# A change to a kernel

A Trainium2 kernel in raw Bass. Each change is traced through the code before it is run; then its result is given, and at the end why.

## The inputs

From the reference program:

~~~python
kernel_name = 'mk_cond_resid_d2_seqx_r8_5a005d'
~~~

The reference program's inputs, by name, type and shape:

~~~text
x: float32 [16, 128, 256]
cond_2048: float32 [16, 256]
L0_cond_W_ih: float32 [256, 768]
L0_cond_W_hh: float32 [256, 768]
L0_cond_b_ih: float32 [768]
L0_cond_b_hh: float32 [768]
L1_cond_ada_w: float32 [256, 1536]
L1_cond_ada_b: float32 [1536]
L1_cond_qkv_w: float32 [256, 6144]
L1_cond_qkv_b: float32 [6144]
L1_cond_out_w: float32 [2048, 256]
L1_cond_out_b: float32 [256]
L1_cond_ffn_w1: float32 [256, 1024]
L1_cond_ffn_b1: float32 [1024]
L1_cond_ffn_w2: float32 [1024, 256]
L1_cond_ffn_b2: float32 [256]
~~~

## The kernel

This version passes the check below. Parts that the changes do not touch are left out, as marked.

~~~python
import concourse.bass as bass
from concourse import mybir
from contextlib import ExitStack
import math
P = 128
B, T, D = 16, 128, 256
KD = D // P
GATES = 3 * D
GM = GATES // P
H, DH = 16, 128
INNER = H * DH
MLP = 4 * D
FM = MLP // P
ADA = 6 * D // P
QUAD = 4
NG = B // QUAD
N = QUAD * T
BS = 8
NBL = T // BS
GB = KD * B
assert BS * B == P
EPS = 1e-6
SCALE = DH ** -0.5
WCOLS = (3 * INNER * KD + H * D + KD * MLP + FM * D)
PB = 4
PC = WCOLS // (NBL * PB)
assert PC * PB * NBL == WCOLS
# ... lines 28 to 36 stand in the diff
AHEAD_PIECES = -(-2 * NA * KD * DH // PC)
LAG = 3
TILES = NG * FM
HALF = N // 2
ROWS_AT, BACK_AT = 13, 17
FORWARD, BACK, HIGH = {5: 0, 6: 1}, {10: 0, 11: 1}, {12: 0, 13: 1}
ROW_TILES = {2: (0, 0), 3: (0, 1), 4: (1, 0), 5: (1, 1)}
# ... lines 44 to 49 stand in the diff
B1 = BO + KD
B2 = B1 + FM
NB = B2 + KD
SH1, SC1, G1, SH2, SC2, G2 = (i * KD for i in range(6))
def build(nc, x, cols_in, gate_rows, W_ih, W_hh, ada_a, ada_r, ada_b, weights, out):
# ... lines 55 to 57 left out
    with ctx:
        def sb(name, shape, dt=f32, scope=ctx):
            return scope.enter_context(nc.sbuf_tensor(name, shape, dt))
# ... lines 61 to 70 left out
        xr = sb("xr", [P, KD, NBL, B * BS])
        y_hi = sb("y_hi", [P, KD, B, T], f16)
        y_lo = sb("y_lo", [P, KD, B, T], f16)
        qk_hi = sb("qk_hi", [P, NA, 2, B, T], f16)
        qk_lo = sb("qk_lo", [P, NA, 2, B, T], f16)
# ... lines 76 to 92 left out
        x32 = sb("x32", [P, 4, KD, P], f32, gru)
        xb_hi = sb("xb_hi", [P, 2, KD, P], f16, gru)
        xb_lo = sb("xb_lo", [P, 2, KD, P], f16, gru)
        hs = sb("hs", [P, 2, BS, GB, 2], f32, gru)
# ... lines 97 to 114 left out
        part = sb("part", [P, 3, QUAD])
# ... lines 116 to 120 left out
        nat0 = sb("nat0", [P, QUAD, D])
# ... lines 122 to 124 left out
        qT_lo = sb("qT_lo", [P, N], f16)
        kT_hi = sb("kT_hi", [P, N], f16)
        kT_lo = sb("kT_lo", [P, N], f16)
        v_hi = sb("v_hi", [P, 3, N], f16)
        v_lo = sb("v_lo", [P, 3, N], f16)
        pT_hi = sb("pT_hi", [P, QUAD, T], f16)
        pT_lo = sb("pT_lo", [P, QUAD, T], f16)
        aT_hi = sb("aT_hi", [P, 2, N], f16)
        aT_lo = sb("aT_lo", [P, 2, N], f16)
        prob = sb("prob", [P, QUAD, T])
        p_hi = sb("p_hi", [P, N], f16)
        p_lo = sb("p_lo", [P, N], f16)
        mx = sb("mx", [P, QUAD])
        nmx = sb("nmx", [P, QUAD])
        den = sb("den", [P, QUAD])
        rden = sb("rden", [P, QUAD])
        gated = sb("gated", [P, KD, QUAD, T])
        hf = sb("hf", [P, 2, N])
        hid_hi = sb("hid_hi", [P, 2, N], f16)
        hid_lo = sb("hid_lo", [P, 2, N], f16)
        bank = [ctx.enter_context(nc.psum_tensor(f"bank{i}", [P, 512], f32)) for i in range(8)]
        wih32, whh32 = (w32[:, i * KD * GATES:(i + 1) * KD * GATES].rearrange("p (k c) -> p k c", k=KD) for i in range(2))
        adar = w32[:, 0:KD * 4 * D].rearrange("p (k c) -> p k c", k=KD)
        bT = small[:, 0:NB]
        cond_row = small[:, NB:NB + GB]
        condT = cond_row.rearrange("p (k b) -> p k b", k=KD)
        condR = small[:, NB + GB:NB + GB + GB * BS].rearrange("p (k r) -> p k r", k=KD)
        AT_O = KD * 3 * INNER
        AT_1 = AT_O + H * D
        AT_2 = AT_1 + KD * MLP
        wq_hi, wq_lo = (w[:, 0:AT_O].rearrange("p (n k c) -> p n k c", k=KD, c=DH) for w in (w_hi, w_lo))
# ... lines 156 to 170 left out
        (r_mm, hn_mm, z_mm, r_ok, z_ok, n_ok, npre_ok, u_ok, hhi_ok, h32_ok, hlo_ok) = sems(
            "r_mm hn_mm z_mm r_ok z_ok n_ok npre_ok u_ok hhi_ok h32_ok hlo_ok")
        xt_hi, xt_lo, xp_lo, qk_mm, qk_h, qk_l = sems("xt_hi xt_lo xp_lo qk_mm qk_h qk_l")
        xr_ok, lb_T, lb_st, lb_ag, lb_ve, lb_r, lb_a, lb_b, lb_B, lb_hi, lb_lo = sems(
# ... lines 175 to 185 left out
        halves = (slice(0, GATES // 2), slice(GATES // 2, GATES))
        r_bank, z_bank, n_bank = (bank[0], bank[3]), (bank[1], bank[6]), (bank[2], bank[7])
        r_cols, z_cols = ([ps[:, 0:BS * GB].rearrange("p (t j) -> p t j", t=BS) for ps in pair]
                          for pair in (r_bank, z_bank))
        n_cols = [ps[:, :].rearrange("p (t j s) -> p t j s", t=BS, s=2) for ps in n_bank]
# ... lines 191 to 199 stand in the diff
            return bank[4 if t == 2 else t % 2]
        def by_block(ap):
            return ap.rearrange("p j (n t) -> p j n t", t=BS)
        @block.sync
        def _(sp):
            def load_x(n):
                sp.dma_start(x32[:, n % 4, :, :], x[n, :, :, :]).then_inc(x_in[n % 4], 16)
            def load_pieces(r):
                sp.dma_start(stage[:, r % 2, :], weights[:, r * PB * PC:(r + 1) * PB * PC]).then_inc(stage_in[r % 2], 16)
            sp.dma_start(grow[:, :], gate_rows).then_inc(grow_in, 16)
            load_x(0)
            sp.dma_start(small[:, :], cols_in).then_inc(small_in, 16)
            sp.wait_ge(whh_in[0], 16)
            load_x(1)
            sp.wait_ge(whh_in[1], 16)
            sp.dma_start(adaw[:, :, :], ada_a).then_inc(adaw_in, 16)
            sp.dma_start(adab[:, :], ada_b[0:2 * D].unsqueeze(0).broadcast_to([P, 2 * D])).then_inc(adaw_in, 16)
            load_pieces(0)
            load_x(2)
            for r in range(NBL - 1):
                if r > 0:
                    sp.wait_ge(piece_lo, r * PB)
# ... lines 222 to 228 stand in the diff
                    sp.wait_ge(whh_l, 2 * KD)
                    sp.dma_start(adar, ada_r).then_inc(rest_in, 16)
            def turn(d):
                for half_ok, src, dst in ((p_h, p_hi, pT_hi), (p_l, p_lo, pT_lo)):
                    sp.wait_ge(half_ok, d + 1)
                    if d > 0:
                        sp.wait_ge(a_mm, d)
                    sp.dma_start_transpose(dst[:, :, :], src[:, :]).then_inc(p_turn, 16)
            for d in range(HEADS):
                turn(d)
            for g in range(NG - 1):
                sp.wait_ge(f_out, g * QUAD + QUAD)
                quad = slice(g * QUAD, (g + 1) * QUAD)
                sp.dma_start(out[:, :, quad, :], xr2[:, :, quad, :]).then_inc(y_out, 16)
            for j in range(QUAD):
                sp.wait_ge(f_out, (NG - 1) * QUAD + j + 1)
                b = (NG - 1) * QUAD + j
                sp.dma_start(out[:, :, b, :], xr2[:, :, b, :]).then_inc(y_out, 16)
            sp.wait_ge(y_out, 16 * (NG - 1 + QUAD))
        @block.gpsimd
        def _(pool):
# ... lines 250 to 256 left out
            add, sub, gtt = ALU.add, ALU.subtract, nc.gpsimd.tensor_tensor
            gtt(sel[:, :], ident[0:GK, 0:2 * GM], ident[0:GK, 32:32 + 2 * GM], add).then_inc(sel_ok, 1)
            pool.wait_ge(sel_ok, 1)
            gtt(selrz[:, :], sel[:, 0:4], sel[:, GM:GM + 4], add).then_inc(selrz_ok, 1)
# ... lines 261 to 265 left out
            nc.gpsimd.tensor_copy(pick[:, 0:2 * GB].rearrange("p (m b) -> p m b", b=B),
                                  selrz[:, :].unsqueeze(2).broadcast_to([GK, 4, B])).then_inc(pick_ok, 1)
# ... lines 268 to 276 left out
            def x_low(n):
                pool.wait_ge(xt_hi, n + 1)
                gtt(xb_lo[:, n % 2, :, :], x32[:, n % 4, :, :], xb_hi[:, n % 2, :, :], sub).then_inc(xp_lo, 1)
# ... lines 280 to 293 left out
            pool.wait_ge(lb_lo, NBL)
# ... lines 295 to 299 left out
            def norm_low(g):
                pool.wait_ge(ln_hi, 2 * g + 2)
                quad = slice(g * QUAD, (g + 1) * QUAD)
                gtt(y_lo[:, :, quad, :].rearrange("p k j t -> p j k t"), yf[:, :, :, :],
                    y_hi[:, :, quad, :].rearrange("p k j t -> p j k t"), sub).then_inc(ln_lo, 1)
            def sum_rest(g):
                quad = slice(g * QUAD, (g + 1) * QUAD)
                pool.wait_ge(o_res, KD * (g + 1))
                for k in range(KD):
                    gtt(xr_v[:, k, quad, :, :], xr_v[:, k, quad, :, :],
                        by_block(gb2[:, k, quad].unsqueeze(2).broadcast_to([P, QUAD, T])), add).then_inc(rest_a, 1)
# ... lines 311 to 322 left out
        def _(pe):
            def product(ps, w, a, start, stop):
                mm = nc.tensor.matmul
                mm(ps, w[0], a[0], start=start, stop=False, skip_group_check=True)
                mm(ps, w[1], a[0], start=False, stop=False, skip_group_check=True)
                return mm(ps, w[0], a[1], start=False, stop=stop, skip_group_check=True)
            def x_bias(n):
                for ps, at, width in ((r_bank, 0, GB), (z_bank, GB, GB), (n_bank, 2 * GB, 2 * GB)):
                    nc.tensor.matmul(ps[n % 2][:, 0:BS * width], gpair[:, :],
                                     pick[:, at:at + width].unsqueeze(1).broadcast_to([GK, BS, width]), start=True,
                                     stop=False, skip_group_check=True)
            def gate_cols(n, m):
                c = slice(m % 2 * B, (m % 2 + 1) * B)
                return (r_cols[n % 2][:, :, c], z_cols[n % 2][:, :, c], n_cols[n % 2][:, :, c, 1])[m // 2]
            def x_products(n, order):
                for m, k, i in order:
                    w, a = ((wih_hi, xb_hi), (wih_lo, xb_hi), (wih_hi, xb_lo))[i]
# ... lines 340 to 346 stand in the diff
            def rows_back(n):
                pe.wait_ge(lb_b, n + 1)
# ... lines 349 to 351 left out
            def row_modulation(half, k):
                mm = nc.tensor.matmul(bank[5 - half][:, 0:D], condR[:, k, :],
# ... lines 354 to 356 left out
            def modulation(m):
                for k in range(KD):
                    mm = nc.tensor.matmul(bank[4][:, m * B:(m + 1) * B], adar[:, k, (m - G1) * P:(m - G1 + 1) * P],
# ... lines 360 to 372 left out
            early, middle, last = slice(0, T - 2 * BS), slice(T - 2 * BS, T - BS), slice(T - BS, T)
            def tall_parts(order, which, t):
                n = SLOTS.index((which, WHOLE[0]))
                ps = bank[which][:, :].rearrange("p (j t) -> p j t", j=QUAD)[:, :, t]
                for k, i in order:
                    w, y = ((wq_hi, y_hi), (wq_lo, y_hi), (wq_hi, y_lo))[i]
# ... lines 379 to 398 stand in the diff
                def high(m0, part=slice(None)):
                    for m, k, half in rows[part]:
                        w = slice((m0 + m) * P, (m0 + m + 1) * P)
                        nc.tensor.matmul(out(m0 + m), half[:, k, w], h_hi[:, k * B:(k + 1) * B, 1], start=False,
                                         stop=False, skip_group_check=True)
                def low(m0):
                    for m in range(2):
                        for k in range(KD):
                            mm = nc.tensor.matmul(out(m0 + m), whh_hi[:, k, (m0 + m) * P:(m0 + m + 1) * P],
                                                  h_lo[:, k * B:(k + 1) * B], start=False, stop=k == KD - 1,
                                                  skip_group_check=True)
                    return mm
                def out(m):
                    c = slice(m % 2 * B, (m % 2 + 1) * B)
# ... lines 413 to 416 left out
                high(2, slice(0, 2))
                pe.wait_ge(hlo_ok, t1)
                low(0).then_inc(r_mm, 1)
                low(4).then_inc(hn_mm, 1)
# ... lines 421 to 427 stand in the diff
                    gru_step(r, s)
                    if s == 0 and r > 0:
# ... lines 430 to 432 left out
                    elif s == 5 and r > 0:
                        rows_back(r - 1)
                    if r < NBL - 1:
# ... lines 436 to 438 left out
                                pe.wait_ge(xp_lo, r)
                        elif s == 2 and r == 0:
# ... lines 441 to 482 stand in the diff
                for j in range(QUAD):
                    for k in range(KD):
                        at = (j % 2 * KD + k) * P
                        mm = nc.tensor.transpose(bank[6 + j // 2][:, at:at + P], xr2[:, k, g * QUAD + j, :], ident[:, :])
                    if j % 2:
                        mm.then_inc(ln_T, 1)
            def norm_back(g):
                pe.wait_ge(ln_xn, 2 * g + 2)
                for j in range(QUAD):
                    for k in range(KD):
                        at = (j % 2 * KD + k) * P
                        mm = nc.tensor.transpose(bank[6 + j // 2][:, at:at + P], xn[:, j, k * P:(k + 1) * P], ident[:, :])
# ... lines 495 to 506 left out
            def pair_back(g, pair):
# ... lines 508 to 512 left out
                for i in range(2 * KD):
                    k = i % KD
                    mm = nc.tensor.transpose(bank[4][:, i * P:(i + 1) * P], xn[:, 2 * pair + i // KD, k * P:(k + 1) * P],
                                             ident[:, :])
                mm.then_inc(ln_B, 1)
            def project_out(d):
# ... lines 519 to 525 stand in the diff
                    w = slice(head * D + k * P, head * D + (k + 1) * P)
                    mm = product(bank[6 + k][:, :], (wo_hi[:, w], wo_lo[:, w]), (aT_hi[:, d % 2, :], aT_lo[:, d % 2, :]),
                                 head == 0, head == H - 1)
                if head == H - 1:
                    mm.then_inc(o_mm, 1)
            def tall(d, which, free, ready):
                g, head = d // H, d % H
                pe.wait_ge(free, whole_before(d))
                w = SLOTS.index((which, head))
                for k in range(KD):
                    mm = product(bank[which][:, :], (wq_hi[:, w, k, :], wq_lo[:, w, k, :]),
                                 (y_hi[:, k, g * QUAD:(g + 1) * QUAD, :], y_lo[:, k, g * QUAD:(g + 1) * QUAD, :]),
# ... lines 538 to 543 left out
            def values(d):
# ... lines 545 to 547 left out
                w = SLOTS.index((2, head))
                for j in range(QUAD):
                    for k in range(KD):
                        mm = product(bank[2][:, j * DH:(j + 1) * DH],
                                     (y_hi[:, k, g * QUAD + j, :], y_lo[:, k, g * QUAD + j, :]),
                                     (wq_hi[:, w, k, :], wq_lo[:, w, k, :]), j == 0 and k == 0, k == KD - 1)
                mm.then_inc(v_mm, 1)
            def scores(d):
                g, head = d // H, d % H
                if head not in AHEAD:
# ... lines 558 to 564 stand in the diff
                    c = slice(j * T, (j + 1) * T)
                    if head in AHEAD:
                        e, b = AHEAD.index(head), g * QUAD + j
                        q, k = (tuple(half[:, e, part, b, :] for half in (qk_hi, qk_lo)) for part in range(2))
                    else:
                        q, k = (qT_hi[:, c], qT_lo[:, c]), (kT_hi[:, c], kT_lo[:, c])
                    mm = product(bank[3][:, c], q, k, j == 0, True)
                mm.then_inc(s_mm, 1)
            def attend(d):
# ... lines 574 to 576 left out
                for j in range(QUAD):
                    c = slice(j * T, (j + 1) * T)
# ... lines 579 to 619 left out
            for d in range(HEADS):
# ... lines 621 to 626 left out
                if i in AHEAD:
# ... lines 628 to 630 left out
                if i not in AHEAD:
# ... lines 632 to 636 left out
                if g > 0 and i in BACK:
                    pair_back(g - 1, BACK[i])
                if d == 0:
# ... lines 640 to 647 stand in the diff
                elif (d + 1) % H not in AHEAD:
                    queries(d + 1)
                if late:
# ... lines 651 to 676 left out
        def _(act):
            copy, ident_f = ACT.Copy, ACT.Identity
# ... lines 679 to 681 left out
            def x_high(n):
                act.wait_ge(x_in[n % 4], (n // 4 + 1) * 16)
                nc.scalar.activation(xb_hi[:, n % 2, :, :], x32[:, n % 4, :, :], copy).then_inc(xt_hi, 1)
            def y_high(n):
                act.wait_ge(lb_B, n + 1)
                nc.scalar.activation(y_hi[:, :, :, n * BS:(n + 1) * BS],
                                     back_ps.rearrange("p k (b t) -> p k b t", b=B), copy).then_inc(lb_hi, 1)
            def piece_high(j):
                r, i = j // PB, j % PB
                if i == 0:
# ... lines 692 to 703 stand in the diff
            def gate_high(hi, full, landed, done, k):
                act.wait_ge(landed[k], 16)
                for c in halves:
# ... lines 707 to 712 left out
            for r in range(NBL):
                for s in range(BS):
                    t1 = r * BS + (s + 1)
# ... lines 716 to 724 left out
                    if s == 1 and r < NBL - 2:
                        x_high(r + 2)
                    elif s in (2, 4, 6, 7):
# ... lines 728 to 743 stand in the diff
                b = slice(g * QUAD + 2 * half, g * QUAD + 2 * half + 2)
                nc.scalar.activation(y_hi[:, :, b, :].rearrange("p k j t -> p j k t"), yf[:, two, :, :], copy
                                     ).then_inc(ln_hi, 1)
            def gate_out(g, k, seqs=range(QUAD)):
                act.wait_ge(o_mm, g + 1)
                for j in seqs:
                    b = g * QUAD + j
                    op = nc.scalar.activation(gated[:, k, j, :], bank[6 + k][:, j * T:(j + 1) * T], ident_f,
                                              bias=gbo[:, k, b:b + 1], scale=ada[:, G1 + k, b:b + 1])
                if seqs[-1] == QUAD - 1:
                    op.then_inc(o_gated, 1)
            def norm_copy(g, pair):
                act.wait_ge(ln_T, 2 * g + pair + 1)
                nc.scalar.activation(nat0[:, 2 * pair:2 * pair + 2, :], bank[4][:, :].rearrange("p (j d) -> p j d", j=2),
# ... lines 758 to 763 left out
            def softmax(d):
# ... lines 765 to 767 left out
                for j in range(QUAD):
                    op = nc.scalar.activation(prob[:, j, :], bank[3][:, j * T:(j + 1) * T], ACT.Exp,
                                              bias=nmx[:, j:j + 1], scale=SCALE, accum_out=den[:, j:j + 1])
                op.then_inc(s_exp, 1)
            def query_high(d):
                act.wait_ge(q_mm, whole_before(d) + 1)
                act.wait_ge(s_mm, d)
                nc.scalar.activation(qT_hi[:, :], bank[0][:, :], ident_f,
                                     bias=bT[:, BQ + d % H:BQ + d % H + 1]).then_inc(q_h, 1)
            def key_high(d):
                act.wait_ge(k_mm, whole_before(d) + 1)
                nc.scalar.activation(kT_hi[:, :], bank[1][:, :], ident_f,
                                     bias=bT[:, BQ + H + d % H:BQ + H + d % H + 1]).then_inc(k_h, 1)
            def value_high(d):
                act.wait_ge(v_mm, d + 1)
                nc.scalar.activation(v_hi[:, d % 3, :], bank[2][:, :], copy).then_inc(v_h, 1)
            def attend_high(d):
                act.wait_ge(a_mm, d + 1)
                nc.scalar.activation(aT_hi[:, d % 2, :], bank[5][:, :], ident_f,
                                     bias=bT[:, BV + d % H:BV + d % H + 1]).then_inc(a_h, 1)
            def feed_forward(t, parts=(slice(0, N),)):
# ... lines 789 to 793 left out
                for i, c in enumerate(parts):
                    nc.scalar.activation(hf[:, a, c], up_bank(t)[:, c], ACT.Gelu,
                                         bias=bT[:, B1 + t % FM:B1 + t % FM + 1]).then_inc(f_gelu, 1)
                    act.wait_ge(f_gelu, t + i + 1)
                    nc.scalar.activation(hid_hi[:, a, c], hf[:, a, c], copy).then_inc(f_hi, 1)
            for d in range(HEADS):
                g, i = d // H, d % H
                if i not in AHEAD:
# ... lines 802 to 804 left out
                if i not in AHEAD:
                    key_high(d)
                if g > 0 and i == LAG:
                    gate_out(g - 1, 1)
# ... lines 809 to 816 stand in the diff
                    gate_out(g - 1, 0)
                if g > 0 and i in FORWARD:
# ... lines 819 to 836 left out
        def _(dve):
            tt, ts, stt = nc.vector.tensor_tensor, nc.vector.tensor_scalar, nc.vector.scalar_tensor_tensor
# ... lines 839 to 849 left out
            tt(gpair[32:GK, :], grow[32:GK, :], ghi[32:GK, :], ALU.subtract).then_inc(gpair_ok, 1)
            def gate_low(lo, full, hi, high, done, k):
                for i, c in enumerate(halves):
                    dve.wait_ge(high, 2 * k + i + 1)
                    tt(lo[:, k, c], full[:, k, c], hi[:, k, c], ALU.subtract).then_inc(done, 1)
            def x_low(n):
                dve.wait_ge(xt_hi, n + 1)
                tt(xb_lo[:, n % 2, :, :], x32[:, n % 4, :, :], xb_hi[:, n % 2, :, :], ALU.subtract).then_inc(xt_lo, 1)
# ... lines 858 to 861 left out
            copy(hs[:, 1, BS - 1, :, 1], cond_row).then_inc(state_ok, 1)
            copy(h_hi[:, :, 1], cond_row).then_inc(hhi_ok, 1)
            dve.wait_ge(state_ok, 1)
            dve.wait_ge(hhi_ok, 1)
# ... lines 866 to 876 stand in the diff
            def rows_var(n):
                dve.wait_ge(lb_st, n + 1)
# ... lines 879 to 881 left out
            def rows_scale(n):
                dve.wait_ge(lb_ag, n + 1)
                dve.wait_ge(rows_ok, 2)
                stt(ra[:, :], row_ps, mvb[:, 0:1], scale_rows[:, :], ALU.subtract, ALU.mult).then_inc(lb_a, 1)
            def rows_shift(n):
                dve.wait_ge(lb_a, n + 1)
                dve.wait_ge(lb_r, n + 1)
                stt(rb[:, :], ra[:, :], rsb[:, :], shift_rows[:, :], ALU.mult, ALU.add).then_inc(lb_b, 1)
            def y_low(n):
                dve.wait_ge(lb_hi, n + 1)
                at = slice(n * BS, (n + 1) * BS)
                tt(y_lo[:, :, :, at], back_ps.rearrange("p k (b t) -> p k b t", b=B), y_hi[:, :, :, at],
                   ALU.subtract).then_inc(lb_lo, 1)
            def row_modulation(half):
                dve.wait_ge(rows_mm, half + 1)
                if half == 0:
                    tt(shift_rows[:, :], bank[5][:, 0:D], adab[:, 0:D], ALU.add).then_inc(rows_ok, 1)
                else:
                    stt(scale_rows[:, :], bank[4][:, 0:D], 1.0, adab[:, D:2 * D], ALU.add, ALU.add
                        ).then_inc(rows_ok, 1)
            def modulation_sums():
                dve.wait_ge(ada_mm, 1)
                tt(ada[:, G1:ADA, :], bank[4][:, G1 * B:ADA * B].rearrange("p (m b) -> p m b", b=B),
                   bT[:, BA + G1:BA + ADA].unsqueeze(2).broadcast_to([P, ADA - G1, B]), ALU.add).then_inc(ada_add, 1)
            def modulation_gates():
                dve.wait_ge(ada_add, 1)
                nc.vector.tensor_scalar_add(ada[:, SC2:SC2 + KD, :], ada[:, SC2:SC2 + KD, :], 1.0).then_inc(ada_ok, 1)
# ... lines 909 to 921 stand in the diff
            for r in range(NBL):
                for s in range(BS):
                    t1 = r * BS + (s + 1)
                    dve.wait_ge(r_ok, t1)
                    dve.wait_ge(hn_mm, t1)
                    nc.vector.tensor_tensor_scan(npre[:, :, :].rearrange("p j s -> p (j s)"),
                                                 zr[:, :, :].rearrange("p j s -> p (j s)"),
                                                 n_bank[r % 2][:, s * 2 * GB:(s + 1) * 2 * GB], 0.0,
                                                 ALU.mult, ALU.add).then_inc(npre_ok, 1)
                    dve.wait_ge(z_ok, t1)
                    before = hs[:, 1 - r % 2, BS - 1, :, 1] if s == 0 else hs[:, r % 2, s - 1, :, 1]
                    tt(nu[:, :, 1], zg[:, :], before, ALU.mult).then_inc(u_ok, 1)
                    dve.wait_ge(u_ok, t1)
                    dve.wait_ge(n_ok, t1)
                    gates = (zz[:, :, :].rearrange("p j s -> p (j s)"), nu[:, :, :].rearrange("p j s -> p (j s)"),
                             0.0, ALU.mult, ALU.add)
                    nc.vector.tensor_tensor_scan(h_hi[:, :, :].rearrange("p j s -> p (j s)"), *gates
                                                 ).then_inc(hhi_ok, 1)
                    nc.vector.tensor_tensor_scan(hs[:, r % 2, s, :, :].rearrange("p j s -> p (j s)"), *gates
                                                 ).then_inc(h32_ok, 1)
                    dve.wait_ge(h32_ok, t1)
                    tt(h_lo[:, :], hs[:, r % 2, s, :, 1], h_hi[:, :, 1], ALU.subtract).then_inc(hlo_ok, 1)
                    if r > 0 and s in row_work:
# ... lines 945 to 971 stand in the diff
                if g < NG - 1:
                    dve.wait_ge(ln_nat, 2 * g + pair + 1)
                else:
# ... lines 975 to 977 left out
            def norm_var(g):
                dve.wait_ge(ln_st, g * QUAD + QUAD)
                even_mean, even_m2, odd_mean, odd_m2 = (st6[:, :, i] for i in (1, 2, 4, 5))
                tt(part[:, 0, :], even_mean, odd_mean, ALU.add).then_inc(ln_ag, 1)
                tt(part[:, 1, :], even_mean, odd_mean, ALU.subtract).then_inc(ln_ag, 1)
                tt(part[:, 2, :], even_m2, odd_m2, ALU.add).then_inc(ln_ag, 1)
                dve.wait_ge(ln_ag, g * 6 + 3)
                ts(mean[:, :], part[:, 0, :], 0.5, None, ALU.mult).then_inc(ln_ag, 1)
                stt(msq[:, :], part[:, 1, :], 0.25, part[:, 1, :], ALU.mult, ALU.mult).then_inc(ln_ag, 1)
                ts(mvar[:, :], part[:, 2, :], 1.0 / D, EPS, ALU.mult, ALU.add).then_inc(ln_ag, 1)
                dve.wait_ge(ln_ag, g * 6 + 6)
                tt(veps[:, :], msq[:, :], mvar[:, :], ALU.add).then_inc(ln_ve, 1)
# ... lines 990 to 1012 left out
            def value_low(d):
                dve.wait_ge(v_h, d + 1)
                tt(v_lo[:, d % 3, :], bank[2][:, :], v_hi[:, d % 3, :], ALU.subtract).then_inc(v_l, 1)
            def prob_low(d):
                dve.wait_ge(p_h, d + 1)
                tt(p_lo[:, :], flat_prob, p_hi[:, :], ALU.subtract).then_inc(p_l, 1)
# ... lines 1019 to 1024 left out
            def query_low(d):
                dve.wait_ge(q_h, whole_before(d) + 1)
                stt(qT_lo[:, :], bank[0][:, :], bT[:, BQ + d % H:BQ + d % H + 1], qT_hi[:, :], ALU.add,
                    ALU.subtract).then_inc(q_l, 1)
            def key_low(d):
                dve.wait_ge(k_h, whole_before(d) + 1)
                stt(kT_lo[:, :], bank[1][:, :], bT[:, BQ + H + d % H:BQ + H + d % H + 1], kT_hi[:, :], ALU.add,
                    ALU.subtract).then_inc(k_l, 1)
            def attend_low(d):
                dve.wait_ge(a_h, d + 1)
                stt(aT_lo[:, d % 2, :], bank[5][:, :], bT[:, BV + d % H:BV + d % H + 1], aT_hi[:, d % 2, :], ALU.add,
                    ALU.subtract).then_inc(a_l, 1)
# ... lines 1037 to 1041 left out
            def feed_forward(t, parts=(slice(0, N),)):
                for i, c in enumerate(parts):
                    dve.wait_ge(f_hi, t + i + 1)
                    tt(hid_lo[:, t % 2, c], hf[:, t % 2, c], hid_hi[:, t % 2, c], ALU.subtract).then_inc(f_lo, 1)
# ... lines 1046 to 1059 left out
            for d in range(HEADS):
# ... lines 1061 to 1077 left out
                    softmax(d - 1)
                if i not in AHEAD:
                    key_low(d)
# ... lines 1081 to 1088 stand in the diff
                    residual(g - 1, 0)
            score_max(HEADS - 1)
            softmax(HEADS - 1)
# ... lines 1092 to 1117 left out
def kernel(**inputs):
# ... lines 1119 to 1135 left out
    weights = [_np.stack([qkv[:, :, which, head] for which, head in SLOTS], axis=1).reshape(P, -1)]
    weights += [by_partition(a[n]).reshape(P, -1) for n in ("out_w", "ffn_w1", "ffn_w2")]
    host = {
        "x": a["x"].reshape(B, NBL, BS, KD, P).transpose(1, 4, 3, 2, 0).reshape(NBL, P, KD, P),
# ... lines 1140 to 1142 left out
        "W_hh": by_partition(a["W_hh"]),
        "ada_a": ada_cols[:, :, :2 * D],
        "ada_r": ada_cols[:, :, 2 * D:],
        "ada_b": a["ada_b"],
        "weights": _np.concatenate(weights, axis=1),
    }
    nc = _bacc.Bacc("TRN2", target_bir_lowering=False, num_devices=1)
    arrays, args = {}, []
    for name, value in host.items():
        v = _np.ascontiguousarray(value)
        arrays[f"in_{name}"] = v
        args.append(nc.dram_tensor(f"in_{name}", v.shape, mybir.dt.from_np(v.dtype), kind="ExternalInput").ap())
    args.append(nc.dram_tensor("out", (P, KD, B, T), mybir.dt.float32, kind="ExternalOutput").ap())
# ... lines 1156 to 1158 left out
    return _np.ascontiguousarray(y.transpose(2, 3, 1, 0).reshape(B, T, D))
~~~

## The check

Each version is built for the chip and then run in the instruction-level simulator with its race detector on. The run must end, and the outputs must be finite and agree with the reference within bounds. A version can fail by a data race, a semaphore race, a deadlock, NaN or inf, wrong values, a read of memory that it has not written, or a refusal by the build. The simulator fills memory that was never written with NaN and refuses most reads of bytes that still belong to an earlier tile.

## Change 1, to the kernel above

~~~diff
--- before.py
+++ after.py
@@ -28,9 +28,10 @@
 GK = 32 + 2 * GM
 QKV_PIECES = -(-3 * INNER * KD // PC)
 HEADS = NG * H
-AHEAD = (0, 14)
+AHEAD = (0, 8, 14)
 NA = len(AHEAD)
-ITEMS = NA * NBL
+ITEMS = [(e, n, 1) for n in range(NBL - 2) for e in range(NA)] + [(0, NBL - 2, 1), (0, NBL - 1, 1)]
+ITEMS += [(e, NBL - 2, 2) for e in range(1, NA)]
 WHOLE = [d for d in range(HEADS) if d % H not in AHEAD]
 SLOTS = [(which, head) for head in AHEAD for which in range(2)]
 SLOTS += [(which, head) for which in range(3) for head in range(H) if (which, head) not in SLOTS]
@@ -44,6 +45,9 @@
 ADA_AT = 3
 STATS, CENTRE, MODULATE = {6: 0, 7: 1}, {9: 0, 10: 1}, {11: 0, 12: 1}
 VAR = 8
+AHEAD_PLACE = {0: (0, (0, 1)), 2: (1, (0,)), 3: (1, (1,)), 5: (2, (0, 1))}
+AHEAD_HIGH = {0: 0, 3: 1, 5: 2}
+AHEAD_LOW = {0: (0, (0,)), 1: (0, (1,)), 4: (1, (0, 1)), 6: (2, (0, 1))}
 BI, BH, BA, BQ = 0, GM, 2 * GM, 2 * GM + ADA
 BV = BQ + 2 * H
 BO = BQ + 3 * H
@@ -191,9 +195,11 @@
         row_ps, back_ps = bank[5][:, 0:D], bank[5][:, D:2 * D].rearrange("p (k c) -> p k c", k=KD)
         xr_v = xr[:, :, :, :].rearrange("p k n (b t) -> p k b n t", b=B)
         flat_prob = prob[:, :, :].rearrange("p j t -> p (j t)")
-        def ahead_bank(e, n, part):
-            ps = bank[4] if n < NBL - 1 else bank[6 + e]
-            return ps[:, 2 * P + part * P:2 * P + (part + 1) * P].rearrange("p (b t) -> p b t", b=B)
+        def ahead_place(item, part):
+            e, n, blocks = ITEMS[item]
+            ps, width = bank[4 if n < NBL - 2 else (4, 7, 4)[e] if (e, n) != (0, NBL - 1) else 6], blocks * BS * B
+            at = slice((4 - 2 * blocks) * P + part * width, (4 - 2 * blocks) * P + (part + 1) * width)
+            return ps[:, at].rearrange("p (b t) -> p b t", b=B), slice(n * BS, (n + blocks) * BS)
         def whole_before(d):
             return sum(w < d for w in WHOLE)
         def up_bank(t):
@@ -222,7 +228,7 @@
                 load_pieces(r + 1)
                 if r + 3 < NBL:
                     if r > 0:
-                        sp.wait_ge(xr_ok, 2 * r)
+                        sp.wait_ge(xr_ok, r)
                     load_x(r + 3)
                 if r == 2:
                     sp.wait_ge(wih_l, 2 * KD)
@@ -340,7 +346,7 @@
                     nc.tensor.matmul(gate_cols(n, m), w[:, k, m * P:(m + 1) * P], a[:, n % 2, k, :], start=False,
                                      stop=False, skip_group_check=True)
             def rows_T(n):
-                pe.wait_ge(xr_ok, 2 * (n + 1))
+                pe.wait_ge(xr_ok, n + 1)
                 for k in range(KD):
                     mm = nc.tensor.transpose(row_ps[:, k * P:(k + 1) * P], xr[:, k, n, :], ident[:, :])
                 mm.then_inc(lb_T, 1)
@@ -379,20 +385,22 @@
                     mm = nc.tensor.matmul(ps, w[:, n, k, :], y[:, k, 0:QUAD, t], start=t.start == 0 and (k, i) == (0, 0),
                                           stop=(k, i) == (KD - 1, 2), skip_group_check=True)
                 return mm
-            def ahead(e, n, part):
-                if part == 0:
-                    pe.wait_ge(lb_lo, n + 1)
-                    if n < NBL - 1 and NA * n + e > 0:
-                        pe.wait_ge(qk_l, NA * n + e)
-                w = SLOTS.index((part, AHEAD[e]))
-                t = slice(n * BS, (n + 1) * BS)
-                for k in range(KD):
-                    mm = product(ahead_bank(e, n, part), (wq_hi[:, w, k, :], wq_lo[:, w, k, :]),
-                                 (y_hi[:, k, :, t], y_lo[:, k, :, t]), k == 0, k == KD - 1)
-                if part == 1:
-                    mm.then_inc(qk_mm, 1)
+            def ahead(item, parts=(0, 1)):
+                e = ITEMS[item][0]
+                for part in parts:
+                    ps, t = ahead_place(item, part)
+                    if part == 0:
+                        pe.wait_ge(lb_lo, t.stop // BS)
+                        if item > 0:
+                            pe.wait_ge(qk_l, min(item, ITEMS.index((0, NBL - 2, 1)) + 1))
+                    w = SLOTS.index((part, AHEAD[e]))
+                    for k in range(KD):
+                        mm = product(ps, (wq_hi[:, w, k, :], wq_lo[:, w, k, :]), (y_hi[:, k, :, t], y_lo[:, k, :, t]),
+                                     k == 0, k == KD - 1)
+                    if part == 1:
+                        mm.then_inc(qk_mm, 1)
             tall_rest = [(k, i) for k in range(KD) for i in range(3)]
-            tall_at = {1: (0, 3), 2: (3, 4), 3: (4, 5), 4: (5, 8), 5: (8, 9), 6: (9, 12)}
+            tall_at = (0, 0, 4, 5, 6, 9, 9, 12)
             def gru_step(r, s):
                 t1 = r * BS + (s + 1)
                 rows = [(m, k, half) for m in range(2) for k in range(KD) for half in (whh_hi, whh_lo)]
@@ -421,7 +429,7 @@
                 high(2, slice(2, 8))
                 low(2).then_inc(z_mm, 1)
             products = [(m, k, i) for m in range(GM) for k in range(KD) for i in range(3)]
-            share = (0, 0, 3, 8, 14, 25, 29, 34, 36)
+            share = (0, 0, 3, 9, 15, 25, 25, 31, 36)
             share_0 = (0, 0, 0, 0, 6, 11, 16, 26, 36)
             for r in range(NBL):
                 for s in range(BS):
@@ -441,42 +449,37 @@
                             pe.wait_ge(xt_lo, 2)
                         now = share if r > 0 else share_0
                         x_products(r + 1, products[now[s]:now[s + 1]])
-                    if s == 0 and r > 1:
-                        ahead(0, r - 2, 1)
-                    elif s in (2, 3) and r > 1 and NA > 1:
-                        ahead(1, r - 2, s - 2)
-                    elif s == 7 and r > 0:
-                        if r == 1:
+                    if r > 1 and s in AHEAD_PLACE:
+                        if r == 2 and s == 0:
                             pe.wait_ge(piece_lo, AHEAD_PIECES)
-                        elif r == NBL - 1:
+                        elif r == NBL - 3 and s == 5:
                             pe.wait_ge(ada_add, 1)
-                        ahead(0, r - 1, 0)
+                        e, parts = AHEAD_PLACE[s]
+                        ahead(NA * (r - 2) + e, parts)
+                    elif s == 7 and r == NBL - 1:
+                        ahead(NA * (NBL - 2))
                     if r == 0 and s in ROW_TILES:
                         if s == 2:
                             pe.wait_ge(adaw_in, 32)
                             pe.wait_ge(small_in, 16)
                         row_modulation(*ROW_TILES[s])
-                    elif r == NBL - 1 and s in tall_at:
+                    elif r == NBL - 1 and s < 7:
                         if s == 1:
                             pe.wait_ge(piece_lo, QKV_PIECES)
                             pe.wait_ge(lb_lo, NBL - 2)
-                        for i in range(*tall_at[s]):
+                        for i in range(tall_at[s], tall_at[s + 1]):
                             tall_parts(tall_rest[i % 6:i % 6 + 1], i // 6, early)
-                    elif G1 <= r - ADA_AT < ADA and s == 6:
+                    elif G1 <= r - ADA_AT < ADA and s == 7:
                         if r - ADA_AT == G1:
                             pe.wait_ge(rest_in, 16)
                         pe.wait_ge(qk_l, NA * (r - 1))
                         modulation(r - ADA_AT)
             rows_T(NBL - 1)
-            ahead(0, NBL - 2, 1)
             pe.wait_ge(lb_lo, NBL - 1)
             for which in range(2):
                 tall_parts(tall_rest, which, middle)
             rows_back(NBL - 1)
-            for part in range(2 * NA - 2):
-                ahead(1, NBL - 2, part)
-            for part in range(2):
-                ahead(0, NBL - 1, part)
+            ahead(ITEMS.index((0, NBL - 1, 1)))
             def norm_rows(g):
                 pe.wait_ge(o_res, KD * (g + 1))
                 pe.wait_ge(ln_y, 2 * g)
@@ -519,7 +522,7 @@
                 g, head = d // H, d % H
                 pe.wait_ge(a_l, d + 1)
                 if d == 0:
-                    pe.wait_ge(qk_l, ITEMS)
+                    pe.wait_ge(qk_l, len(ITEMS))
                 for k in range(KD):
                     if g > 0 and head == 0:
                         pe.wait_ge(o_gated, KD * (g - 1) + k + 1)
@@ -558,7 +561,7 @@
                     pe.wait_ge(q_l, whole_before(d) + 1)
                     pe.wait_ge(k_l, whole_before(d) + 1)
                 elif d == 0:
-                    pe.wait_ge(qk_l, NA * (NBL - 1) + 1)
+                    pe.wait_ge(qk_l, ITEMS.index((0, NBL - 1, 1)) + 1)
                 if d > 0:
                     pe.wait_ge(s_exp, d)
                 for j in range(QUAD):
@@ -640,8 +643,8 @@
                     scores(0)
                     tall_parts(tall_rest, 0, last).then_inc(q_mm, 1)
                     tall_parts(tall_rest, 1, last).then_inc(k_mm, 1)
-                    for part in range(2 * NA - 2):
-                        ahead(1, NBL - 1, part)
+                    for e in range(1, NA):
+                        ahead(ITEMS.index((e, NBL - 2, 2)))
                 elif d == HEADS - 1:
                     pe.wait_ge(q_l, len(WHOLE))
                     up(0)
@@ -692,12 +695,13 @@
                     act.wait_ge(stage_in[r % 2], (r // 2 + 1) * 16)
                 nc.scalar.activation(w_hi[:, j * PC:(j + 1) * PC], stage[:, r % 2, i * PC:(i + 1) * PC], copy
                                      ).then_inc(piece_hi, 1)
-            def ahead_high(e, n):
-                act.wait_ge(qk_mm, NA * n + e + 1)
-                t = slice(n * BS, (n + 1) * BS)
+            def ahead_high(item):
+                e = ITEMS[item][0]
+                act.wait_ge(qk_mm, item + 1)
                 for part in range(2):
+                    ps, t = ahead_place(item, part)
                     at = BQ + part * H + AHEAD[e]
-                    op = nc.scalar.activation(qk_hi[:, e, part, :, t], ahead_bank(e, n, part), ident_f, bias=bT[:, at:at + 1])
+                    op = nc.scalar.activation(qk_hi[:, e, part, :, t], ps, ident_f, bias=bT[:, at:at + 1])
                 op.then_inc(qk_h, 1)
             act.wait_ge(zero_ok, 1)
             nc.scalar.activation(zg[:, :], zr[:, :, 0], ACT.Sigmoid).then_inc(table_ok, 1)
@@ -728,16 +732,12 @@
                         piece_high(r * PB + (2, 4, 6, 7).index(s))
                     elif s == 5 and r > 0:
                         y_high(r - 1)
-                    elif s == 0 and r > 1:
-                        ahead_high(0, r - 2)
-                    elif s == 3 and r > 1 and NA > 1:
-                        ahead_high(1, r - 2)
+                    if r > 1 and s in AHEAD_HIGH:
+                        ahead_high(NA * (r - 2) + AHEAD_HIGH[s])
             nc.scalar.activation(spare[:, :], nhalf[:, :], ACT.Exp)
-            ahead_high(0, NBL - 2)
+            ahead_high(NA * (NBL - 2))
             y_high(NBL - 1)
-            if NA > 1:
-                ahead_high(1, NBL - 2)
-            ahead_high(0, NBL - 1)
+            ahead_high(ITEMS.index((0, NBL - 1, 1)))
             def norm_high(g, half):
                 act.wait_ge(ln_y, 2 * g + half + 1)
                 two = slice(2 * half, 2 * half + 2)
@@ -809,8 +809,8 @@
                 if d > 0:
                     prob_high(d - 1)
                 value_high(d)
-                if d == 1 and NA > 1:
-                    ahead_high(1, NBL - 1)
+                if 0 < d < NA:
+                    ahead_high(ITEMS.index((d, NBL - 2, 2)))
                 if d > 1:
                     attend_high(d - 2)
                 if g > 0 and i == LAG - 1:
@@ -866,11 +866,11 @@
             tt(h_lo[:, :], cond_row, h_hi[:, :, 1], ALU.subtract).then_inc(hlo_ok, 1)
             for k in range(KD):
                 gate_low(whh_lo, whh32, whh_hi, whh_h, whh_l, k)
-            def rows_sum(n, t):
-                dve.wait_ge(h32_ok, n * BS + t.stop)
-                tt(xr[:, :, n, :].rearrange("p k (b t) -> p k b t", b=B)[:, :, :, t],
-                   x32[:, n % 4, :, :].rearrange("p k (t b) -> p k b t", b=B)[:, :, :, t],
-                   hs[:, n % 2, t, :, 1].rearrange("p t (k b) -> p k b t", b=B), ALU.add).then_inc(xr_ok, 1)
+            def rows_sum(n):
+                dve.wait_ge(h32_ok, (n + 1) * BS)
+                tt(xr[:, :, n, :].rearrange("p k (b t) -> p k b t", b=B),
+                   x32[:, n % 4, :, :].rearrange("p k (t b) -> p k b t", b=B),
+                   hs[:, n % 2, :, :, 1].rearrange("p t (k b) -> p k b t", b=B), ALU.add).then_inc(xr_ok, 1)
             def rows_stats(n):
                 dve.wait_ge(lb_T, n + 1)
                 nc.vector.bn_stats(stb[:, :], row_ps).then_inc(lb_st, 1)
@@ -909,13 +909,13 @@
                 for dst, gate_tile, bias in ((gbo, G1, BO), (gb2, G2, B2)):
                     tt(dst[:, :, :], ada[:, gate_tile:gate_tile + KD, :], spread(bT[:, bias:bias + KD], KD), ALU.mult
                        ).then_inc(ada_ok, 1)
-            def ahead_low(e, n, parts=range(2)):
-                t = slice(n * BS, (n + 1) * BS)
+            def ahead_low(item, parts=(0, 1)):
+                e = ITEMS[item][0]
+                dve.wait_ge(qk_h, item + 1)
                 for part in parts:
+                    ps, t = ahead_place(item, part)
                     at = BQ + part * H + AHEAD[e]
-                    dve.wait_ge(qk_h, NA * n + e + 1)
-                    op = stt(qk_lo[:, e, part, :, t], ahead_bank(e, n, part), bT[:, at:at + 1], qk_hi[:, e, part, :, t],
-                             ALU.add, ALU.subtract)
+                    op = stt(qk_lo[:, e, part, :, t], ps, bT[:, at:at + 1], qk_hi[:, e, part, :, t], ALU.add, ALU.subtract)
                     if part == 1:
                         op.then_inc(qk_l, 1)
             row_work = {0: rows_stats, 1: rows_var, 2: rows_scale, 3: rows_shift, 5: y_low}
@@ -945,27 +945,22 @@
                         row_work[s](r - 1)
                     if r == 0 and s == 0:
                         x_low(1)
-                    if s < 2 and r > 1:
-                        ahead_low(0, r - 2, [s])
-                    elif s in (4, 5) and r > 1:
-                        ahead_low(1, r - 2, [s - 4])
-                    elif s == 6:
-                        rows_sum(r, slice(0, 6))
-                    elif s == 7:
-                        rows_sum(r, slice(6, BS))
+                    if r > 1 and s in AHEAD_LOW:
+                        e, parts = AHEAD_LOW[s]
+                        ahead_low(NA * (r - 2) + e, parts)
+                    if s == 7:
+                        rows_sum(r)
                     if r == 0 and s in (3, 5):
                         row_modulation(s // 5)
-                    elif r == NBL - 1 and s == 5:
+                    elif r == NBL - 3 and s == 4:
                         modulation_sums()
                     elif r == NBL - 1 and s == 7:
                         modulation_gates()
             for s, work in row_work.items():
                 if s == 5:
-                    ahead_low(0, NBL - 2)
+                    ahead_low(NA * (NBL - 2))
                 work(NBL - 1)
-            if NA > 1:
-                ahead_low(1, NBL - 2)
-            ahead_low(0, NBL - 1)
+            ahead_low(ITEMS.index((0, NBL - 1, 1)))
             def rows(g, j):
                 return nat0[:, j, :] if g < NG - 1 else bank[6 + j // 2][:, j % 2 * D:(j % 2 + 1) * D]
             def norm_stats(g, pair):
@@ -1081,8 +1076,8 @@
                 if d > 0:
                     prob_low(d - 1)
                 value_low(d)
-                if d == 1 and NA > 1:
-                    ahead_low(1, NBL - 1)
+                if 0 < d < NA:
+                    ahead_low(ITEMS.index((d, NBL - 2, 2)))
                 if d > 1:
                     attend_low(d - 2)
                 if g > 0 and i == LAG:
~~~

### Trace

1. Diff in order.
 - `AHEAD` gains head 8, so NA=3. `ITEMS` becomes a list. The `qk_hi`/`qk_lo` shapes, `SLOTS`, `WHOLE` and `AHEAD_PIECES` follow.
 - `AHEAD_PLACE`, `AHEAD_HIGH` and `AHEAD_LOW` are schedule tables. `ADA_AT = 3` is a context line.
 - `ahead_place` maps banks 4, 6 and 7.
 - The `xr_ok` thresholds in sp `load_x` and PE `rows_T` are halved.
 - `ahead(item, parts)`, `tall_at` and `share` are rewritten.
 - The PE loop gets new ahead places. The `ada_add` wait moves to r == NBL-3, s == 5. `modulation` moves from s 6 to s 7. The tail is rewritten.
 - The `project_out` and `scores` thresholds on `qk_l` change, as do the items at d == 0.
 - Act gets `ahead_high(item)` and a new tail. d = 1, 2 take the double items.
 - DVE gets `rows_sum(n)` in one piece and `ahead_low(item)`. `modulation_sums` moves to r == NBL-3, s == 4. The tail changes.

2. Item numbering. n=0..13 with e=0..2 gives items 0..41. Then (0,14,1) is 42, (0,15,1) is 43, (1,14,2) is 44 and (2,14,2) is 45, so the length is 46. In the loop, r=2 issues 0,1,2 and r=15 issues 39,40,41. At r=15, s=7, `ahead(NA * (NBL - 2))` is item 42. After the loop come 43, then 44 and 45 at d == 0. Act runs 42, 43, then 44 at d=1 and 45 at d=2. DVE runs the same order. `act.wait_ge(qk_mm, item + 1)` and `dve.wait_ge(qk_h, item + 1)` match one increment per item. This numbering closes.

3. Are the y blocks ready for each item? Items of r use n=r-2 and wait for `lb_lo` >= r-1. `y_low(r-2)` runs in DVE step s=5 of r-1, so it is available. Item 42 needs `lb_lo` >= 15, from `y_low(14)` at r=15, s=5. Items 44 and 45 have t.stop=128 and wait for 16, from the DVE tail. Closed.

4. Bank reuse. Blocks=1 gives columns 256..511. Blocks=2 gives 0..511, exactly one bank of 512 fp32. Each item waits for `qk_l` >= item, capped at 43. Item 43 uses bank 6 and item 44 uses bank 7 (e=1). Item 45 uses bank 4, whose last ahead user, item 42, has index+1 = 43, so the cap covers it. `project_out` waits for 46 before banks 6 and 7.

5. `AHEAD_PIECES`: WCOLS=20480, PC=320, ceil(1536/320)=5. Piece 4 is cast at r=1, s=2, before the wait at r=2. Closed. `share` rises 0,0,3,9,15,25,25,31,36, and `tall_at` ends at 12. Both cover everything.

6. `rows_sum(n)` increments `xr_ok` once per block and waits for `h32_ok` >= 8(n+1). `rows_T(n)` waits for n+1, and sp at r waits for r before loading r+3 into slot (r-1)%4, which `rows_sum(r-1)` read. Consistent.

7. The moved modulation sums. ADA = 6*256//128 = 12, KD = 2 and G1 = 4. PE runs `modulation(r - ADA_AT)` under `G1 <= r - ADA_AT < ADA and s == 7`, so m=4 falls at r=7, m=5 at r=8, m=10 at r=13 and m=11 at r=14. The last matmul for bank 4 columns 176..191 is therefore queued at r=14, s=7.

8. Does the reader now run earlier than that? DVE has `elif r == NBL - 3 and s == 4: modulation_sums()`, which is r=13, s=4. It first does `dve.wait_ge(ada_mm, 1)` and then reads `bank[4][:, G1 * B:ADA * B]`, columns 64..191. At that point PE has issued only m=4..9 (r=7..12). Before the change the read stood at r=15, s=5, after m=11 at r=14, s=6.

9. Where is `ada_mm` incremented? The line is among those left out of `modulation`. The only wait is for the value 1, over a read of all eight column groups, and the earlier version passed. The increment that makes that wait cover m=11 is the one at m=11, so the semaphore first reaches 1 at r=14, s=7.

10. Follow the queues. DVE stops at r=13, s=4 before any later step, so `h_hi` and `hhi_ok` for the following steps never come. PE queues its steps in order. `gru_step(13, 5)` and later need h products from DVE, and at r=13, s=5 PE also meets `pe.wait_ge(ada_add, 1)`, which only `modulation_sums` increments. m=11 lies behind both on PE, so PE waits for DVE and DVE waits for PE. The Trainium skill's overview page gives no way round: each engine is one instruction stream joined only by semaphores.

11. Could an earlier increment avoid the cycle? Then the read would take columns 160..191 before m=10 and m=11 were written, and the race detector or values would object. No printed line orders those matmuls before the read.

12. Space. `qk_hi` plus `qk_lo` grow by 16384 bytes, from 32768 to 49152 per partition. Printed tensors give `xr` 16384 and y 16384; w, whose declarations are left out, takes 81920 (20480 columns, f16, hi and lo). With qk that is 163840. The gru scope adds 10240 for x32, xb and hs, plus casts, stage and row tiles whose declarations are left out. The Trainium skill's SBUF page gives about 208 KiB usable. The total may come near or over, but cannot be formed from printed lines, so a build refusal stays a secondary possibility.

13. Weighing. Items, banks and `xr_ok` counts hold. The decisive fault is `modulation_sums` at r=13 against the last modulation at r=14, which stops every schedule. The forecast is a hang, with a build refusal for space as the lesser alternative.

Verdict before the run: it deadlocks (chance of passing: 4 in 100).

### Result

The version was refused by the build.

~~~text
AssertionError: ran out of SBUF while allocating tensor x32 (dt.float32[128, 4, 2, 128]); need 4096B, have 3296B (base=226048, top=229344)
  line 1151, in kernel: build(nc, *args)
  line 97, in build: x32 = sb("x32", [P, 4, KD, P], f32, gru)
  line 64, in sb: return scope.enter_context(nc.sbuf_tensor(name, shape, dt))
~~~

## Why change 1 failed

Another version passed the same check. Against the failing version:

~~~diff
--- before.py
+++ after.py
@@ -42,7 +42,7 @@
 ROWS_AT, BACK_AT = 13, 17
 FORWARD, BACK, HIGH = {5: 0, 6: 1}, {10: 0, 11: 1}, {12: 0, 13: 1}
 ROW_TILES = {2: (0, 0), 3: (0, 1), 4: (1, 0), 5: (1, 1)}
-ADA_AT = 3
+ADA_AT = 1
 STATS, CENTRE, MODULATE = {6: 0, 7: 1}, {9: 0, 10: 1}, {11: 0, 12: 1}
 VAR = 8
 AHEAD_PLACE = {0: (0, (0, 1)), 2: (1, (0,)), 3: (1, (1,)), 5: (2, (0, 1))}
@@ -143,12 +143,12 @@
         den = sb("den", [P, QUAD])
         rden = sb("rden", [P, QUAD])
         gated = sb("gated", [P, KD, QUAD, T])
-        hf = sb("hf", [P, 2, N])
         hid_hi = sb("hid_hi", [P, 2, N], f16)
         hid_lo = sb("hid_lo", [P, 2, N], f16)
         bank = [ctx.enter_context(nc.psum_tensor(f"bank{i}", [P, 512], f32)) for i in range(8)]
         wih32, whh32 = (w32[:, i * KD * GATES:(i + 1) * KD * GATES].rearrange("p (k c) -> p k c", k=KD) for i in range(2))
         adar = w32[:, 0:KD * 4 * D].rearrange("p (k c) -> p k c", k=KD)
+        hf = nat0[:, :, :].rearrange("p (a j) d -> p a (j d)", a=2)
         bT = small[:, 0:NB]
         cond_row = small[:, NB:NB + GB]
         condT = cond_row.rearrange("p (k b) -> p k b", k=KD)
@@ -1141,7 +1141,7 @@
         "ada_b": a["ada_b"],
         "weights": _np.concatenate(weights, axis=1),
     }
-    nc = _bacc.Bacc("TRN2", target_bir_lowering=False, num_devices=1)
+    nc = _bacc.Bacc("TRN2", target_bir_lowering=False, num_devices=1, dynamic_dma_scratch_size=1024)
     arrays, args = {}, []
     for name, value in host.items():
         v = _np.ascontiguousarray(value)
~~~

The rule comes from the message: a tensor must fit between `base` and `top`. `x32` needs 4 × 2 × 128 × 4 = 4096 B per partition. The build had 229344 − 226048 = 3296 B, so it is 800 B short.

`AHEAD = (0, 8, 14)` raises `NA` from 2 to 3. One head costs 2 × 16 × 128 × 2 = 8192 B in `qk_hi` and the same in `qk_lo`, so both, allocated before `x32`, grow by 16384 B. With two heads, other tensors unchanged, 19680 B would have been free at `x32`.

`dynamic_dma_scratch_size=1024` is what removes the reported refusal. The skill's SBUF page gives the DMA-descriptor scratch as 16 KiB, so likely 15360 B come back. That covers the 800 B, and also the 2048 B of `xb_hi` and `xb_lo` and the 4096 B of `hs`. The space is really freed; the check is not silenced.

Making `hf` a view of `nat0` saves another 2 × 512 × 4 = 4096 B, but `hf` was declared after `x32`. It relieves only later allocations; whether those would have failed is not run.

On a chip. The build refuses this version, so no program exists and nothing reaches a chip.

The trace in hindsight. Step 12 reached the right quantity and dropped it: "may come near or over, but cannot be formed from printed lines". Its 163840 B and 10240 B are right. The uses indicate much more: `w32` 12288 B, `stage` 10240 B, four f16 gate-weight halves 12288 B, `adaw` 4096 B, `adab` 2048 B. If they are separate tensors, that makes 215040 B against the page's 208 KiB, 212992 B. Growth of 16384 B this near the limit deserved first place.

Step 13 also ranked wrongly: a build refusal precedes any hang.

The second fault, in steps 7 to 10, follows from the printed schedule: `modulation(11)` stood at r=14, while `modulation_sums` moved to r=13, s=4. It was not run, and the place of the `ada_mm` increment is inferred. Step 10 errs in one detail: the initial state counts once in `hlo_ok`, and DVE writes `h_lo` of step 4 before it calls `modulation_sums`, so `gru_step(13, 5)` has its inputs. PE would stop after it, at `pe.wait_ge(ada_add, 1)`. The passing version does not have it: `ADA_AT = 1` puts m=11 at r=12.

To carry over. When a change enlarges a tensor that stays allocated under later scopes, add up the bytes, sizing hidden tensors from their uses, and count the DMA scratch, before ranking any run-time fault first.
